# A change to a kernel

A Trainium2 kernel in raw Bass. Each change is traced through the code before it is run; then its result is given, and at the end why.

## The inputs

From the reference program:

~~~python
kernel_name = 'mk_prb_d1_jaxref_r4_6a2564'
_drawn_inputs = setup_inputs
def setup_inputs(seed: int=0):
    np.random.seed(seed)
    _w = jnp.asarray
    def _L0_attn_setup():
        import jax, jax.numpy as jnp
        import numpy as np
        B, T, D = (2, 512, 256)
        H, W = (16, 64)
        HD = D // H
        key = jax.random.key(seed)
        ks = jax.random.split(key, 5)
        s = 0.02
        return {'x': jax.random.normal(ks[0], (B, T, D), dtype=jnp.float32), 'Wqkv': jax.random.normal(ks[1], (3 * D, D), dtype=jnp.float32) * s, 'bqkv': jax.random.normal(ks[2], (3 * D,), dtype=jnp.float32) * s, 'Wo': jax.random.normal(ks[3], (D, D), dtype=jnp.float32) * s, 'bo': jax.random.normal(ks[4], (D,), dtype=jnp.float32) * s}
    _L0_attn_in = _L0_attn_setup()
    def _L0_ffn_setup():
        import jax, jax.numpy as jnp
        import numpy as np
        DIM = 256
        HIDDEN = 768
        SCALE = 1.0 / 127.0
        def _dequant(w_int, dtype):
            return w_int.astype(dtype) * jnp.asarray(SCALE, dtype)
        key = jax.random.key(seed)
        k_x, k_g, k_u, k_d = jax.random.split(key, 4)
        x = jax.random.normal(k_x, (4, 512, DIM), dtype=jnp.float32)
        w_gate = jax.random.randint(k_g, (HIDDEN, DIM), -127, 128, dtype=jnp.int32)
        w_up = jax.random.randint(k_u, (HIDDEN, DIM), -127, 128, dtype=jnp.int32)
        w_down = jax.random.randint(k_d, (DIM, HIDDEN), -127, 128, dtype=jnp.int32)
        return {'x': x, 'w_gate': w_gate, 'w_up': w_up, 'w_down': w_down}
    _L0_ffn_in = _L0_ffn_setup()
    _d = {'L0_attn_x': _L0_attn_in['x'], 'L0_attn_Wqkv': _L0_attn_in['Wqkv'], 'L0_attn_bqkv': _L0_attn_in['bqkv'], 'L0_attn_Wo': _L0_attn_in['Wo'], 'L0_attn_bo': _L0_attn_in['bo'], 'L0_ffn_w_gate': _L0_ffn_in['w_gate'], 'L0_ffn_w_up': _L0_ffn_in['w_up'], 'L0_ffn_w_down': _L0_ffn_in['w_down']}
    _x0 = _d['L0_attn_x']
    _d['L0_attn_x'] = jax.random.normal(jax.random.fold_in(jax.random.key(seed), 1), (1, 4096, 256), dtype=_x0.dtype)
    del _x0
    return _d
def setup_inputs(seed=0):
    import zlib
    import numpy as np
    out = dict(_drawn_inputs(seed))
    spreads = {}
    factors = {'L0_attn_Wqkv': 64.0, 'L0_attn_bqkv': 64.0, 'L0_attn_Wo': 64.0, 'L0_attn_bo': 64.0}
    for name, (base, spread) in spreads.items():
        noise = np.random.default_rng([zlib.crc32(name.encode()), seed]).standard_normal(out[name].shape)
        drawn = base * np.exp(spread * noise) if base else spread * noise
        out[name] = jnp.asarray(drawn.astype(out[name].dtype))
    for name, factor in factors.items():
        out[name] = (out[name] * factor).astype(out[name].dtype)
    return out
~~~

## The kernel

This version passes the check below. Parts that the changes do not touch are left out, as marked.

~~~python
from contextlib import ExitStack
import numpy as np
import concourse.bass as bass
from concourse import mybir
ALU = mybir.AluOpType
ACT = mybir.ActivationFunctionType
AX = mybir.AxisListType
F32 = mybir.dt.float32
F32R = mybir.dt.float32r
BF16 = mybir.dt.bfloat16
I32 = mybir.dt.int32
P = 128
T, D, HID = 4096, 256, 768
H, HD, W = 16, 16, 64
CH = 256
NC = T // CH
TPC = CH // P
KT = D // P
HT = HID // P
NQ = 4
QH = H // NQ
ROWS = 6 * HD + 1
VALID = 6 * HD
AUG = 112
SELR = W + 3 * H
NEG = -1.0e38
EPS = 1e-5
QSCALE = 1.0 / float(np.sqrt(HD))
WSCALE = 1.0 / 127.0
VW = HD + 1
PRODUCTS = ((0, 0), (0, 1), (0, 2), (1, 0), (1, 1), (2, 0))
WQKV, WO, WG = 0, KT * 6, KT * 6 + KT * 2
WU = WG + KT * HT
WD = WU + KT * HT
NBLK = WD + HT * 2
def head_of(g):
    return 8 * (g % 2) + g // 2
def window_mask():
    r, s = np.arange(W)[:, None], np.arange(2 * W)[None, :]
    outside = ((s < W) & (s <= r)) | ((s >= W) & (s - W > r))
    return np.where(outside, NEG, 0.0).astype(np.float32)
def shape_constants():
    bf = np.dtype("bfloat16")
    eye = np.eye(W, dtype=np.float32)
    mask = window_mask()
    sel = np.zeros((SELR, H, P), np.float32)
    sel[:W] = mask[:, None, :]
    for part in range(3):
        for g in range(H):
            sel[W + part * H + g, g, :] = 1.0
    left = np.zeros((P, W), np.float32)
    left[np.arange(P), np.arange(P) % W] = 1.0
    return {
        "ident": np.eye(P, dtype=np.float32),
        "identb": np.eye(P, dtype=np.float32).astype(bf),
        "pair": np.concatenate([eye, eye], 1).astype(bf),
        "mask4": np.tile(mask[:, None, :], (1, QH, 1)).astype(bf),
        "sel": sel.astype(bf),
        "left": left.astype(bf),
    }
def layer_program(nc, x, Wqkv, bqkv, Wo, bo, w_gate, w_up, w_down,
                  ident, identb, pair, mask4, sel, left, out):
    x_c = x.rearrange("a (c j p) d -> (a c) p j d", p=P, j=TPC)
    out_c = out.rearrange("a (c j p) d -> (a c) p j d", p=P, j=TPC)
    bqk_rows = bqkv[0:2 * D].rearrange("(m p) -> m p", p=P)
    bv_row = bqkv[2 * D:3 * D].rearrange("(a n) -> a n", a=1)
    bo_row = bo.rearrange("(a n) -> a n", a=1)
    with ExitStack() as ctx:
        def sb(name, shape, dt):
            return ctx.enter_context(nc.sbuf_tensor(name, shape, dt))
        def sem(name):
            return ctx.enter_context(nc.semaphore(name))
        def bank(name, dt=F32, n=512):
            return ctx.enter_context(nc.psum_tensor(name, [P, n], dt))
        ps_s = [bank(f"ps_s{i}") for i in range(2)]
        ps_t = [bank(f"ps_t{i}") for i in range(2)]
        ps_y = [bank(f"ps_y{i}") for i in range(2)]
        ps_d = [bank(f"ps_d{i}") for i in range(2)]
        identity = sb("identity", [P, P], F32)
        identity_b = sb("identity_b", [P, P], BF16)
        pair_eye = sb("pair_eye", [W, P], BF16)
        mask_quad = sb("mask_quad", [W, QH * P], BF16)
        mask_sel = sb("mask_sel", [SELR, H, P], BF16)
        minus_half = sb("minus_half", [P, TPC], F32)
        eps = sb("eps", [P, TPC], F32)
        one = sb("one", [P, H], F32)
        minus_one = sb("minus_one", [P, H], F32)
        bqk_in = sb("bqk_in", [4, P], F32)
# ... lines 89 to 113 left out
        parts = (q_parts[:], k_parts[:, :, :, W:W + CH])
        wide = lambda t: t.rearrange("p (m t) -> p m t", m=2)
        v_f = sb("v_f", [P, TPC * D], F32)
        v_win = sb("v_win", [P, 2, TPC, 2, 2, H, VW], BF16)
        q_aug = [sb(f"q_aug{i}", [AUG, H // 2, 2, CH], BF16) for i in range(2)]
        k_aug = [sb(f"k_aug{i}", [AUG, H // 2, 2, W + CH], BF16) for i in range(2)]
        row_max = sb("row_max", [P, 2, H], F32)
# ... lines 121 to 127 left out
        recip = sb("recip", [P, 2, QH * 2], F32)
# ... lines 129 to 141 left out
        def pairs(ap):
            return ap.bitcast(F32)
# ... lines 144 to 147 left out
        NAUG = len(aug_fills)
# ... lines 149 to 151 left out
        NSET = len(first_fills) + len(fills)
        s_ident = sem("s_ident")
        s_const = sem("s_const")
# ... lines 155 to 167 left out
        s_xin = [sem(f"s_xin{i}") for i in range(2)]
# ... lines 169 to 190 left out
        s_s = sem("s_s")
        s_max = sem("s_max")
        s_nm = sem("s_nm")
        s_mT = sem("s_mT")
# ... lines 195 to 199 left out
        s_pv = sem("s_pv")
        s_rec = sem("s_rec")
        s_y = sem("s_y")
        s_gu = sem("s_gu")
# ... lines 204 to 208 left out
        s_yT = sem("s_yT")
        s_yhi = sem("s_yhi")
        s_ylo = sem("s_ylo")
        s_out = sem("s_out")
        s_res = sem("s_res")
        s_done = [sem(f"s_done{i}") for i in range(2)]
        NCONST = 7
        QA, KA, VA = 16 * 6, 16 * 6, 16 * 3
        def wait(eng, s, count):
            if not isinstance(count, int) or count > 0:
                eng.wait_ge(s, count)
        def value(eng, count):
            if isinstance(count, int):
                return count
            register = eng.alloc_register(f"count{nc.next_id()}")
            eng.reg_mov(register, count)
            return eng.snap(register, min_val=0)
        def sweep(eng, step):
            step(0, 0)
            step(1, 1)
            with eng.Fori(1, NC // 2 - 1) as i:
                step(2 * i, 0)
                step(2 * i + 1, 1)
            step(NC - 2, 0)
            step(NC - 1, 1)
        def is_last(c, n=1):
            return isinstance(c, int) and c >= NC - n
        def is_first(c):
            return isinstance(c, int) and c == 0
        def hidden_bank(m):
            return 0 if m in (1, 3) else 1
        def slot_ahead(c, b, k):
            n = k + NQ + 1
            tile = TPC * c + n // NQ
            j = n // NQ
            if isinstance(c, int) and tile >= TPC * NC:
                return None
            return tile, j % TPC, (b if j < TPC else 1 - b), n % NQ
        max_cols_T = ps_s[1][:].bitcast(BF16)[0:SELR, 0:P]
        block = ctx.enter_context(nc.Block())
        @block.sync
        def _(sp):
            sp.dma_start(x_in[:, 0], x_c[0]).then_inc(s_xin[0], 16)
            sp.dma_start(identity[:], ident).then_inc(s_ident, 16)
            sp.dma_start(raw_qkv[:], Wqkv.rearrange("(o p) d -> p o d", p=P)).then_inc(s_raw[0], 16)
            sp.dma_start(x_in[:, 1], x_c[1]).then_inc(s_xin[1], 16)
            sp.dma_start(bqk_in[:], bqk_rows).then_inc(s_bqin, 16)
            sp.dma_start(bv[:], bv_row.partition_broadcast(P)).then_inc(s_const, 16)
            sp.dma_start(bo_rows[:], bo_row.partition_broadcast(P)).then_inc(s_const, 16)
            sp.dma_start(identity_b[:], identb).then_inc(s_const, 16)
            sp.dma_start(pair_eye[:], pair).then_inc(s_const, 16)
            sp.dma_start(mask_quad[:].rearrange("r (h s) -> r h s", h=QH), mask4).then_inc(s_const, 16)
            sp.dma_start(mask_sel[:], sel).then_inc(s_const, 16)
            sp.dma_start(max_cols[:, 0:W], left).then_inc(s_const, 16)
            sp.dma_start(raw_o[:], Wo.rearrange("(o p) d -> p o d", p=P)).then_inc(s_raw[1], 16)
            for n, w in enumerate((w_gate, w_up, w_down)):
                sp.dma_start(raw_i[:, n].rearrange("p (o d) -> p o d", d=w.shape[1]),
                             w.rearrange("(o p) d -> p o d", p=P)).then_inc(s_raw[2 + n], 16)
            def lay_out_v(c, b):
                prev = 1 - b
                c1, t1, vw = value(sp, c + 1), value(sp, 8 * (c - 1)), value(sp, VA * c)
                wait(sp, s_pv, t1)
                sp.wait_ge(s_vhi, c1)
                sp.wait_ge(s_vlo, c1)
                wait(sp, s_vwin, vw)
                sp.dma_start(v_win[W:P, b, :, :, 0], v_win[0:W, b, :, :, 1]).then_inc(s_vwin, 16)
                sp.dma_start(v_win[0:W, b, 1, :, 0], v_win[W:P, b, 0, :, 1]).then_inc(s_vwin, 16)
                sp.dma_start(v_win[0:W, b, 0, :, 0], v_win[W:P, prev, 1, :, 1]).then_inc(s_vwin, 16)
            def lay_out_qk(c, b):
                t1, q_split, k_split = value(sp, 8 * (c - 1)), value(sp, 2 * c + 1), value(sp, 2 * c + 2)
                sp.wait_ge(s_qkmid, q_split)
                sp.wait_ge(s_qklo, q_split)
                wait(sp, s_t, t1)
                if isinstance(c, int) and c < 2:
                    sp.wait_ge(s_augset, NAUG)
                for slot, (part, _) in enumerate(PRODUCTS):
                    rows = slice(slot, VALID, len(PRODUCTS))
                    sp.dma_start(q_aug[b][rows].rearrange("r h m t -> r (h m t)"),
                                 q_parts[:, part].rearrange("p m t -> p (m t)")).then_inc(s_qaug, 16)
                if isinstance(c, int) and c == 2:
                    sp.dma_start(k_aug[0][VALID:ROWS, :, :, 0:W], k_aug[1][VALID:ROWS, :, :, 0:W]).then_inc(s_open, 16)
                sp.wait_ge(s_qkmid, k_split)
                sp.wait_ge(s_qklo, k_split)
                for slot, (_, part) in enumerate(PRODUCTS):
                    rows = slice(slot, VALID, len(PRODUCTS))
                    sp.dma_start(k_aug[b][rows].rearrange("r h m t -> r (h m t)"),
                                 k_parts[:, part].rearrange("p m t -> p (m t)")).then_inc(s_kaug, 16)
            def step(c, b):
                c0, c1 = value(sp, c), value(sp, c + 1)
                if not is_last(c, 2):
                    sp.wait_ge(s_xbo, c1)
                    sp.wait_ge(s_xn, c1)
                    sp.dma_start(x_in[:, b], x_c[c + 2]).then_inc(s_xin[b], 16)
                if not is_last(c):
                    lay_out_qk(c + 1, 1 - b)
                    lay_out_v(c + 1, 1 - b)
                if not is_first(c):
                    sp.wait_ge(s_res, c0)
                    sp.dma_start(out_c[c - 1], out_rows[:, 1 - b].rearrange("p (j d) -> p j d", j=TPC)) \
                        .then_inc(s_done[1 - b], 16)
            sp.wait_ge(s_set, NSET)
            lay_out_qk(0, 0)
            lay_out_v(0, 0)
            sweep(sp, step)
            sp.wait_ge(s_res, NC)
            sp.dma_start(out_c[NC - 1], out_rows[:, 1].rearrange("p (j d) -> p j d", j=TPC)).then_inc(s_done[1], 16)
            sp.wait_ge(s_done[0], 16 * (NC // 2))
            sp.wait_ge(s_done[1], 16 * (NC // 2))
        @block.tensor
        def _(pe):
            def dense(dst, stat_hi, stat_lo, mov_hi, mov_lo, first, last):
                pairs = [(stat_hi, mov_hi), (stat_lo, mov_hi), (stat_hi, mov_lo)]
                pairs = [(a, m) for a, m in pairs if a is not None and m is not None]
                for n, (a, m) in enumerate(pairs):
                    mm = pe.matmul(dst, a, m, start=first and n == 0, stop=last and n == len(pairs) - 1,
                                   skip_group_check=True)
                return mm
            def weight_blocks():
                blocks = [(raw_qkv[:, o, k * P:(k + 1) * P], 0) for k in range(KT) for o in range(6)]
# ... lines 328 to 332 left out
                blocks += [(src[:, o, k * P:(k + 1) * P], 4) for k in range(HT) for o in range(2)]
                return blocks
            blocks = weight_blocks()
            def transpose_weights(n):
                for i in range(4):
                    src, come = blocks[4 * n + i]
                    if come < 2:
                        pe.wait_ge(s_raw[come], 16)
                    else:
                        pe.wait_ge(s_int, come - 1)
                    dst = ps_d[n % 2][:, i * P:(i + 1) * P]
                    if 4 * n + i < 6 * KT and (4 * n + i) % 6 < 4:
                        dst = dst.rearrange("p (d h) -> p h d", d=HD)
                        src = src.rearrange("p (a n) -> p a n", a=1)
                    mm = pe.transpose(dst, src, identity[:])
                mm.then_inc(s_wT, 1)
            def transpose_x(c, bank=1):
                pe.wait_ge(s_xn, c + 1)
                for k in range(KT):
                    for j in range(TPC):
                        mm = pe.transpose(ps_d[bank][:, k * CH + j * P:k * CH + (j + 1) * P],
                                          xn[:, j, k * P:(k + 1) * P], identity[:])
                mm.then_inc(s_xT, 1)
# ... lines 356 to 371 left out
            def transpose_y(c):
                pe.wait_ge(s_y, 4 * (c + 1))
                for k in range(KT):
                    for j in range(TPC):
                        mm = pe.transpose(ps_d[0][:, k * CH + j * P:k * CH + (j + 1) * P],
                                          y[:, j, k * P:(k + 1) * P], identity[:])
                mm.then_inc(s_yT, 1)
            def output(c, b, j, exact):
                dst = ps_d[0][:, j * D:(j + 1) * D]
                for k in range(KT):
                    tok = slice(k * CH + j * P, k * CH + (j + 1) * P)
                    blk = WO + k * 2
                    dense(dst, yT_hi[:, tok], yT_lo[:, tok],
                          w_hi[:, blk:blk + 2].rearrange("p a n -> p (a n)"),
                          w_lo[:, blk:blk + 2].rearrange("p a n -> p (a n)"), k == 0, False)
                for k in range(HT):
                    blk = WD + k * 2
                    tok = slice(j * P, (j + 1) * P)
                    mm = dense(dst, h_hi[:, b, k, tok], h_lo[:, b, k, tok],
                               w_hi[:, blk:blk + 2].rearrange("p a n -> p (a n)"),
                               None if exact else w_lo[:, blk:blk + 2].rearrange("p a n -> p (a n)"),
                               False, k == HT - 1)
                if j == TPC - 1:
                    mm.then_inc(s_out, 1)
            def gate_up(c, b, m, exact):
                for n, first in enumerate((WG, WU)):
                    for k in range(KT):
                        blk = first + k * HT + m
                        mm = dense(ps_d[hidden_bank(m)][:, n * CH:(n + 1) * CH], w_hi[:, blk],
                                   None if exact else w_lo[:, blk], xT_hi[:, b, k], xT_lo[:, b, k],
                                   k == 0, k == KT - 1)
                mm.then_inc(s_gu, 1)
            def scores_by_query(t, j, b, u):
                n = NQ * t + u
                wait(pe, s_max, n - 1)
                pe.matmul(ps_s[u % 2][:], pair_eye[:], mask_quad[:], start=True, stop=False, skip_group_check=True)
                for i in range(QH):
                    g = QH * u + i
                    for half in range(2):
                        tok = j * P + half * W
                        mm = pe.matmul(ps_s[u % 2][half * W:(half + 1) * W, i * P:(i + 1) * P],
                                       q_aug[b][0:ROWS, g // 2, g % 2, tok:tok + W],
                                       k_aug[b][0:ROWS, g // 2, g % 2, tok:tok + P],
                                       start=False, stop=(i == QH - 1), skip_group_check=True)
                mm.then_inc(s_s, 1)
            def transpose_max(t):
                pe.wait_ge(s_nm, 5 * (t + 1))
                pe.transpose(max_cols_T, max_cols[:], identity_b[:]).then_inc(s_mT, 1)
            def scores_by_key(t, j, b, u):
                n = NQ * t + u
                wait(pe, s_exp, n - 1)
                for i in range(QH):
                    g = QH * u + i
                    pe.matmul(ps_t[u % 2][:, i * P:(i + 1) * P], mask_sel[:, g], max_rows[:, j],
                              start=True, stop=False, skip_group_check=True)
                    for half in range(2):
                        tok = j * P + half * W
                        mm = pe.matmul(ps_t[u % 2][:, i * P + half * W:i * P + (half + 1) * W],
                                       k_aug[b][0:ROWS, g // 2, g % 2, tok:tok + P],
                                       q_aug[b][0:ROWS, g // 2, g % 2, tok:tok + W],
                                       start=False, stop=True, skip_group_check=True)
                mm.then_inc(s_t, 1)
            def weighted_v(t, j, b, u):
                n = NQ * t + u
                pe.wait_ge(s_phi, n + 1)
                pe.wait_ge(s_plo, n + 1)
                wait(pe, s_y, 2 * t - 1 + u // 2)
                dst = ps_y[u // 2]
                for i in range(QH):
                    g = QH * u + i
                    col = (g % 8) * 2 * VW
                    o = dst[:, col:col + 2 * VW].rearrange("p (a v) -> p a v", a=2)
                    hi, lo = p_hi[:, u % 2, i * P:(i + 1) * P], p_lo[:, u % 2, i * P:(i + 1) * P]
                    v_hi, v_lo = v_win[:, b, j, 0, :, head_of(g)], v_win[:, b, j, 1, :, head_of(g)]
                    pe.matmul(o, hi, v_hi, start=True, stop=False, skip_group_check=True)
                    pe.matmul(o, hi, v_lo, start=False, stop=False, skip_group_check=True)
                    mm = pe.matmul(o, lo, v_hi, start=False, stop=True, skip_group_check=True)
                mm.then_inc(s_pv, 1)
            def fillers(c, b, k, exact):
                nb = 1 - b
                if k == 0:
# ... lines 453 to 498 left out
                elif k == 6 and not is_last(c):
# ... lines 500 to 503 left out
                    gate_up(c + 1, nb, 1, exact)
                elif k == 7 and not is_last(c):
                    pe.wait_ge(s_hf, HT * c + 7)
                    gate_up(c + 1, nb, 2, exact)
                    transpose_max(TPC * c + 2)
            def step(c, b, exact):
                for k in range(TPC * NQ):
                    j, u = k // NQ, k % NQ
                    t = TPC * c + j
                    ahead = slot_ahead(c, b, k)
                    if u == 0:
                        pe.wait_ge(s_mrow, t + 1)
                    if ahead is not None:
                        if k == NQ - 1:
                            pe.wait_ge(s_qaug, QA * (c + 2))
                            pe.wait_ge(s_kaug, KA * (c + 2))
                            if is_first(c - 1):
                                pe.wait_ge(s_open, 16)
                        scores_by_query(*ahead)
                    scores_by_key(t, j, b, u)
                    fillers(c, b, k, exact)
                    if k == 1:
                        pe.wait_ge(s_vwin, VA * (c + 1))
                    if k > 0:
                        before = k - 1
                        weighted_v(TPC * c + before // NQ, before // NQ, b, before % NQ)
                    elif not is_first(c):
                        weighted_v(t - 1, 1, 1 - b, NQ - 1)
            def all_steps(exact):
                gate_up(0, 0, 0, exact)
                gate_up(0, 0, 1, exact)
                pe.wait_ge(s_hf, 1)
                gate_up(0, 0, 2, exact)
                sweep(pe, lambda c, b: step(c, b, exact))
                weighted_v(2 * NC - 1, 1, 1, NQ - 1)
                pe.wait_ge(s_hf, HT * NC)
                transpose_y(NC - 1)
                pe.wait_ge(s_yhi, NC)
                pe.wait_ge(s_ylo, NC)
                pe.wait_ge(s_hhi, HT * NC)
                pe.wait_ge(s_hlo, HT * NC)
                for j in range(TPC):
                    output(NC - 1, 1, j, exact)
            pe.wait_ge(s_ident, 16)
            for n in range(3):
# ... lines 549 to 571 left out
            for n in range(4, NBLK // 4):
# ... lines 573 to 577 left out
                transpose_weights(n)
            pe.wait_ge(s_const, 16 * NCONST)
            pe.wait_ge(s_qaug, QA)
            pe.wait_ge(s_kaug, KA)
# ... lines 582 to 587 left out
            pe.wait_ge(s_rest, 1)
            pe.matmul(ps_t[0][0:1, 0:1], rest_sum[:], ones_col[:], start=True, stop=True).then_inc(s_restps, 1)
            transpose_max(0)
            pe.wait_ge(s_rest, 2)
# ... lines 592 to 598 left out
        def _(act):
            def f32(ap):
                return ap.bitcast(F32)
            def normalise(c, b):
                act.wait_ge(s_ln, 4 * (c + 1))
                wait(act, s_xT, c)
                for j in range(TPC):
                    ins = act.activation(xn[:, j], x_in[:, b, j], ACT.Identity, scale=rstd[:, j:j + 1], bias=shift[:, j:j + 1])
                ins.then_inc(s_xn, 1)
            def x_high(c, b, bank=1):
                act.wait_ge(s_xT, c + 1)
                wait(act, s_gu, HT * (c - 1))
                act.activation(xT_hi[:, b].rearrange("p k t -> p (k t)"), ps_d[bank][:], ACT.Copy).then_inc(s_xhi, 1)
# ... lines 612 to 623 left out
            def qk_middle(c, which):
                act.wait_ge(s_qkr, 2 * c + which + 1)
                act.activation(parts[which][:, 1], wide(qk_f[:, which]), ACT.Copy).then_inc(s_qkmid, 1)
            def v_high(c, b):
                act.wait_ge(s_vf, c + 1)
                wait(act, s_pv, 8 * (c - 1))
                wait(act, s_vwin, VA * c)
                act.activation(v_win[:, b, :, 0, 1, :, 0:HD], v_f[:].rearrange("p (j h d) -> p j h d", j=TPC, h=H),
                               ACT.Copy).then_inc(s_vhi, 1)
            def y_high(c):
                act.wait_ge(s_yT, c + 1)
                wait(act, s_out, c)
                act.activation(yT_hi[:], ps_d[0][:], ACT.Copy).then_inc(s_yhi, 1)
            def exponentials(t, u):
                n = NQ * t + u
                act.wait_ge(s_t, n + 1)
                wait(act, s_plo, n - 1)
                act.activation(p_f[:, u % 2], ps_t[u % 2][:], ACT.Exp).then_inc(s_exp, 1)
            def p_high(t, u):
                n = NQ * t + u
                act.wait_ge(s_exp, n + 1)
                wait(act, s_pv, n - 1)
                act.activation(p_hi[:, u % 2], p_f[:, u % 2], ACT.Copy).then_inc(s_phi, 1)
            def gate_tanh(c, m):
                act.wait_ge(s_gu, HT * c + m + 1)
                wait(act, s_gt, HT * c + m - 1)
                src = ps_d[hidden_bank(m)]
                act.activation(tanh_g[:, m % 2], src[:, 0:CH], ACT.Tanh, scale=0.5 * WSCALE).then_inc(s_tanh, 1)
            def h_high(c, b, m):
                act.wait_ge(s_hf, HT * c + m + 1)
                wait(act, s_out, c - 1)
                act.activation(h_hi[:, b, m], h_f[:, m % 2], ACT.Copy).then_inc(s_hhi, 1)
            def max_out(t, j):
                act.wait_ge(s_mT, t + 1)
                wait(act, s_t, NQ * (t - 1))
                act.activation(max_rows[:, j], max_cols_T, ACT.Copy).then_inc(s_mrow, 1)
            def step(c, b):
                nb = 1 - b
                for k in range(TPC * NQ):
                    j, u = k // NQ, k % NQ
                    t = TPC * c + j
                    exponentials(t, u)
                    if u == NQ - 1 and not (is_last(c) and j == 1):
                        max_out(t + 1, 1 - j)
                    p_high(t, u)
                    if k < 4:
                        h_high(c, b, k + 2)
                    elif k >= 6 and not is_last(c):
                        h_high(c + 1, nb, k - 6)
                    if k == 2 and not is_first(c):
                        y_high(c - 1)
                    elif k in (4, 5) and not is_last(c, 2):
                        qk_out(c + 2, k - 4, bank=5 - k)
                    if k < 3:
                        gate_tanh(c, k + 3)
                    elif k >= 5 and not is_last(c):
                        gate_tanh(c + 1, k - 5)
                    if k == 1 and not is_last(c):
                        v_high(c + 1, nb)
                    elif k in (5, 6) and not is_last(c, 2):
                        qk_middle(c + 2, k - 5)
                    if k == 2 and not is_last(c, 2):
                        normalise(c + 2, b)
                    elif k == 3 and not is_last(c, 2):
                        x_high(c + 2, b)
            def weights_high(n):
                act.wait_ge(s_wT, n + 1)
                act.activation(w_hi[:, 4 * n:4 * n + 4].rearrange("p a n -> p (a n)"), ps_d[n % 2][:],
                               ACT.Copy).then_inc(s_whi, 1)
# ... lines 693 to 721 left out
            max_out(0, 0)
            gate_tanh(0, 0)
            h_high(0, 0, 0)
            gate_tanh(0, 1)
            h_high(0, 0, 1)
            gate_tanh(0, 2)
            sweep(act, step)
            y_high(NC - 1)
        @block.vector
        def _(dve):
            def f32(ap):
                return ap.bitcast(F32)
            def moments(c, b):
                dve.wait_ge(s_xin[b], 16 * ((c - b) // 2 + 1) if isinstance(c, int) else 8 * (c - b) + 16)
                wait(dve, s_ln, 4 * c)
                for j in range(TPC):
                    ins = dve.bn_stats(stats[:, j], x_in[:, b, j])
                ins.then_inc(s_stats, 1)
            def mean_and_variance(c):
                for j in range(TPC):
                    ins = dve.bn_aggr(meanvar[:, j], stats[:, j])
                ins.then_inc(s_mv, 1)
            def x_low(c, b, bank=1):
                dve.wait_ge(s_xhi, c + 1)
                dve.tensor_tensor(xT_lo[:, b].rearrange("p k t -> p (k t)"), ps_d[bank][:],
                                  f32(xT_hi[:, b].rearrange("p k t -> p (k t)")), ALU.subtract).then_inc(s_xlo, 1)
            def v_out(c, bank=1):
                dve.wait_ge(s_proj, 3 * c + 3)
                if is_first(c):
                    dve.wait_ge(s_const, 16 * NCONST)
                wait(dve, s_vlo, c)
                dve.tensor_tensor(v_f[:].rearrange("p (j n) -> p j n", j=TPC), ps_d[bank][:].rearrange("p (j n) -> p j n", j=TPC),
                                  bv[:].rearrange("p (a n) -> p a n", a=1).to_broadcast([P, TPC, D]), ALU.add).then_inc(s_vf, 1)
            def halo(c):
                dve.wait_ge(s_kaug, KA * c)
                dve.tensor_copy(k_parts[:, :, :, 0:W], k_parts[:, :, :, CH:CH + W]).then_inc(s_halo, 1)
            def y_low(c):
                dve.wait_ge(s_yhi, c + 1)
                dve.tensor_tensor(yT_lo[:], ps_d[0][:], f32(yT_hi[:]), ALU.subtract).then_inc(s_ylo, 1)
            def residual(c, b):
                dve.wait_ge(s_out, c + 1)
                dve.wait_ge(s_xbo, c + 1)
                wait(dve, s_done[b], 16 * ((c - b) // 2) if isinstance(c, int) else 8 * (c - b))
                dve.tensor_tensor(out_rows[:, b], ps_d[0][:], x_bo[:, b].rearrange("p j d -> p (j d)"), ALU.add).then_inc(s_res, 1)
            def maxima(t, j, u):
                n = NQ * t + u
                dve.wait_ge(s_s, n + 1)
                if u == 0:
                    wait(dve, s_nm, 5 * (t - 1))
                dve.tensor_reduce(row_max[:, j, QH * u:QH * u + QH], ps_s[u % 2][:].rearrange("p (h s) -> p h s", h=QH),
                                  AX.X, ALU.max).then_inc(s_max, 1)
            def p_low(t, u):
                n = NQ * t + u
                dve.wait_ge(s_phi, n + 1)
                dve.tensor_tensor(p_lo[:, u % 2], p_f[:, u % 2], p_hi[:, u % 2], ALU.subtract).then_inc(s_plo, 1)
            def hidden(c, m):
                dve.wait_ge(s_tanh, HT * c + m + 1)
                src = ps_d[hidden_bank(m)]
                dve.scalar_tensor_tensor(tanh_g[:, m % 2], tanh_g[:, m % 2], 1.0, src[:, 0:CH], ALU.add, ALU.mult).then_inc(s_gt, 1)
                dve.wait_ge(s_gt, HT * c + m + 1)
                wait(dve, s_hhi, HT * c + m - 1)
                wait(dve, s_hlo, HT * c + m - 1)
                dve.scalar_tensor_tensor(h_f[:, m % 2], tanh_g[:, m % 2], 0.5 * WSCALE ** 3, src[:, CH:2 * CH],
                                         ALU.mult, ALU.mult).then_inc(s_hf, 1)
            def normalise_y(c, t, j, n8):
                dve.wait_ge(s_pv, NQ * t + 2 * n8 + 2)
                if n8 == 0 and j == 0:
                    wait(dve, s_yT, c)
                v = ps_y[n8][:, 0:8 * 2 * VW].rearrange("p (h m a v) -> p h m a v", h=4, m=2, a=2)
                for half in range(2):
                    rows = slice(half * W, (half + 1) * W)
                    ins = dve.reciprocal(recip[rows, n8].rearrange("p (h m) -> p h m", m=2), v[rows, :, :, half, HD])
                ins.then_inc(s_rec, 1)
                dve.wait_ge(s_rec, 2 * t + n8 + 1)
                for half in range(2):
                    rows = slice(half * W, (half + 1) * W)
                    dst = y[rows, j].rearrange("p (m h d) -> p h m d", m=2, h=8)[:, 4 * n8:4 * n8 + 4]
                    r = recip[rows, n8].rearrange("p (h m a) -> p h m a", m=2, a=1).to_broadcast([W, 4, 2, HD])
                    ins = dve.tensor_tensor(dst, v[rows, :, :, half, 0:HD], r, ALU.mult)
                ins.then_inc(s_y, 1)
            def step(c, b):
                nb = 1 - b
                for k in range(TPC * NQ):
                    j, u = k // NQ, k % NQ
                    t = TPC * c + j
                    if k > 0:
                        p_low(TPC * c + (k - 1) // NQ, (k - 1) % NQ)
                    elif not is_first(c):
                        p_low(t - 1, NQ - 1)
                    ahead = slot_ahead(c, b, k)
                    if ahead is not None:
                        maxima(ahead[0], ahead[1], ahead[3])
                    if k == 1 and not is_first(c):
                        normalise_y(c - 1, t - 1, 1, 1)
                    elif k in (3, 7):
                        normalise_y(c, t, j, 0)
                    elif k == 5:
                        normalise_y(c, t - 1, 0, 1)
                    if k == 0:
                        hidden(c, 3)
                        if not is_last(c):
                            v_out(c + 1)
                        if not is_last(c, 2):
                            moments(c + 2, b)
                    elif k == 1:
                        if not is_last(c, 2):
                            dve.wait_ge(s_stats, c + 3)
                        hidden(c, 4)
                        if not is_last(c, 2):
                            mean_and_variance(c + 2)
                    elif k == 2:
                        if not is_first(c):
                            y_low(c - 1)
                        hidden(c, 5)
                    elif k == 3 and not is_last(c, 2):
                        x_low(c + 2, b)
                    elif k == 4:
                        if not is_first(c):
                            residual(c - 1, nb)
                        if not is_last(c, 2):
                            halo(c + 2)
                    elif k >= 6 and not is_last(c):
                        if k == 6:
                            hidden(c + 1, 0)
                        hidden(c + 1, k - 5)
            def weights_low(n):
                dve.wait_ge(s_whi, n + 1)
                span = slice(4 * n, 4 * n + 4)
                dve.tensor_tensor(w_lo[:, span].rearrange("p a n -> p (a n)"), ps_d[n % 2][:],
                                  f32(w_hi[:, span].rearrange("p a n -> p (a n)")), ALU.subtract).then_inc(s_wlo, 1)
# ... lines 852 to 872 left out
            maxima(1, 1, 0)
            dve.wait_ge(s_restps, 1)
            dve.tensor_copy(rest_total[:], ps_t[0][0:1, 0:1]).then_inc(s_rest, 1)
            hidden(0, 0)
            hidden(0, 1)
            hidden(0, 2)
            sweep(dve, step)
            p_low(2 * NC - 1, NQ - 1)
            normalise_y(NC - 1, 2 * NC - 1, 1, 1)
            y_low(NC - 1)
            residual(NC - 1, 1)
        @block.gpsimd
        def _(pool):
            def scale_and_shift(c, b):
                pool.wait_ge(s_mv, c + 1)
                wait(pool, s_xn, c)
                pool.tensor_tensor(var_eps[:], meanvar[:, :, 1], eps[:], ALU.add).then_inc(s_ln, 1)
                pool.tensor_tensor(neg_mean[:], meanvar[:, :, 0], minus_one[:, 0:TPC], ALU.mult).then_inc(s_ln, 1)
                pool.wait_ge(s_ln, 4 * c + 2)
                pool.tensor_tensor(rstd[:], var_eps[:], minus_half[:], ALU.pow).then_inc(s_ln, 1)
                pool.wait_ge(s_ln, 4 * c + 3)
                pool.tensor_tensor(shift[:], neg_mean[:], rstd[:], ALU.mult).then_inc(s_ln, 1)
            def qk_rest(c, which):
                pool.wait_ge(s_qkhi, 4 * c + 2 * which + 2)
                pool.wait_ge(s_qkf, 4 * c + 2 * which + 2)
                pool.tensor_tensor(wide(qk_f[:, which]), wide(qk_f[:, which]), parts[which][:, 0], ALU.subtract).then_inc(s_qkr, 1)
            def qk_low(c, which):
                pool.wait_ge(s_qkmid, 2 * c + which + 1)
                pool.tensor_tensor(parts[which][:, 2], wide(qk_f[:, which]), parts[which][:, 1], ALU.subtract).then_inc(s_qklo, 1)
            def v_low(c, b):
                pool.wait_ge(s_vhi, c + 1)
                pool.tensor_tensor(v_win[:, b, :, 1, 1, :, 0:HD], v_f[:].rearrange("p (j h d) -> p j h d", j=TPC, h=H),
                                   v_win[:, b, :, 0, 1, :, 0:HD], ALU.subtract).then_inc(s_vlo, 1)
            def add_bo(c, b):
                pool.wait_ge(s_xin[b], 16 * ((c - b) // 2 + 1) if isinstance(c, int) else 8 * (c - b) + 16)
                wait(pool, s_res, c - 1)
                pool.tensor_tensor(x_bo[:, b], x_in[:, b],
                                   bo_rows[:].rearrange("p (a n) -> p a n", a=1).to_broadcast([P, TPC, D]), ALU.add).then_inc(s_xbo, 1)
            def h_low(c, b, m):
                pool.wait_ge(s_hhi, HT * c + m + 1)
                pool.tensor_tensor(h_lo[:, b, m], h_f[:, m % 2], h_hi[:, b, m].bitcast(F32), ALU.subtract).then_inc(s_hlo, 1)
            def max_parts(t, j):
                base = 5 * t
                pool.wait_ge(s_max, NQ * (t + 1))
                wait(pool, s_mT, t)
                parts = [max_cols[:, W + H * n:W + H * (n + 1)] for n in range(3)]
                pool.tensor_tensor(neg_max[:], row_max[:, j], minus_one[:], ALU.mult).then_inc(s_nm, 1)
                pool.tensor_tensor(parts[0], row_max[:, j], minus_one[:], ALU.mult).then_inc(s_nm, 1)
                pool.wait_ge(s_nm, base + 2)
                pool.tensor_tensor(neg_max_rest[:], neg_max[:], parts[0], ALU.subtract).then_inc(s_nm, 1)
                pool.wait_ge(s_nm, base + 3)
                pool.tensor_tensor(parts[1], neg_max_rest[:], one[:], ALU.mult).then_inc(s_nm, 1)
                pool.wait_ge(s_nm, base + 4)
                pool.tensor_tensor(parts[2], neg_max_rest[:], parts[1], ALU.subtract).then_inc(s_nm, 1)
            def step(c, b):
                h_low(c, b, 2)
                if not is_last(c, 2):
                    scale_and_shift(c + 2, b)
                max_parts(TPC * c + 1, 1)
                h_low(c, b, 3)
                if not is_last(c):
                    v_low(c + 1, 1 - b)
                h_low(c, b, 4)
                h_low(c, b, 5)
                if not is_last(c, 2):
                    qk_rest(c + 2, 0)
                if not is_last(c):
                    add_bo(c + 1, 1 - b)
                if not is_last(c, 2):
                    qk_rest(c + 2, 1)
                    qk_low(c + 2, 0)
                if not is_last(c):
                    max_parts(TPC * c + 2, 0)
                    h_low(c + 1, 1 - b, 0)
                if not is_last(c, 2):
                    qk_low(c + 2, 1)
                if not is_last(c):
                    h_low(c + 1, 1 - b, 1)
            def fill(n, tile, first_value):
                wait(pool, s_set, n)
                pool.memset(tile, first_value).then_inc(s_set, 1)
            for n, (tile, first_value) in enumerate(first_fills):
                fill(n, tile, first_value)
            pool.wait_ge(s_set, len(first_fills))
            scale_and_shift(0, 0)
            pool.wait_ge(s_ln, 4)
            for n, (tile, first_value) in enumerate(fills):
                fill(len(first_fills) + n, tile, first_value)
            pool.wait_ge(s_set, NSET)
            scale_and_shift(1, 1)
            pool.wait_ge(s_ln, 8)
            for n, (tile, first_value) in enumerate(aug_fills[0:2]):
                if n > 0:
                    pool.wait_ge(s_augset, n)
                pool.memset(tile, first_value).then_inc(s_augset, 1)
            pool.wait_ge(s_augset, 2)
            qk_rest(0, 0)
# ... lines 970 to 973 left out
            pool.wait_ge(s_vlo, 1)
            for n, (tile, first_value) in enumerate(aug_fills[2:]):
                pool.wait_ge(s_augset, 2 + n)
                pool.memset(tile, first_value).then_inc(s_augset, 1)
            pool.wait_ge(s_augset, NAUG)
            qk_rest(1, 0)
            qk_rest(1, 1)
            qk_low(1, 0)
            qk_low(1, 1)
            pool.wait_ge(s_const, 16 * NCONST)
            add_bo(0, 0)
            max_parts(0, 0)
            h_low(0, 0, 0)
            h_low(0, 0, 1)
            sweep(pool, step)
_INS = ["L0_attn_x", "L0_attn_Wqkv", "L0_attn_bqkv", "L0_attn_Wo", "L0_attn_bo",
        "L0_ffn_w_gate", "L0_ffn_w_up", "L0_ffn_w_down"]
def kernel(**inputs):
    import concourse.bacc as bacc
    from concourse.bass_utils import run_bass_kernel_spmd
    nc = bacc.Bacc("TRN2", target_bir_lowering=False, num_devices=1)
    arrays, args = {}, []
    named = {name: np.ascontiguousarray(inputs[name]) for name in _INS} | shape_constants()
    for name, a in named.items():
        arrays[f"in_{name}"] = a
        args.append(nc.dram_tensor(f"in_{name}", a.shape, mybir.dt.from_np(a.dtype), kind="ExternalInput").ap())
    out = nc.dram_tensor("out_rows_dram", (1, T, D), F32, kind="ExternalOutput").ap()
    layer_program(nc, *args, out)
    r = run_bass_kernel_spmd(nc, [arrays], core_ids=[0])
    return r.results[0]["out_rows_dram"]
~~~

## The check

Each version is built for the chip and then run in the instruction-level simulator with its race detector on. The run must end, and the outputs must be finite and agree with the reference within bounds. A version can fail by a data race, a semaphore race, a deadlock, NaN or inf, wrong values, a read of memory that it has not written, or a refusal by the build. The simulator fills memory that was never written with NaN and refuses most reads of bytes that still belong to an earlier tile. The race detector takes semaphore waits and drains, with what follows from them, as order. Queue order serves between TensorE's matmuls and transposes, except in the row-tile case below; on another engine it does not order a compute instruction's write after an earlier compute instruction's read, whatever the distance. It also counts as data races, when nothing orders them, two engines on one PSUM bank and 32-partition quadrant, reads included; two matmuls from different row tiles of one tiling mode into one bank and quadrant; and two Pool instructions in which different Q7 cores both read or both write the same 16 partitions, the cores being counted from each operand's start partition. A wait on an engine's compute instruction covers its earlier compute instructions. Most reads of SBUF or PSUM bytes last written under another tensor's name are refused, padding included.

## Change 1, to the kernel above

~~~diff
--- before.py
+++ after.py
@@ -41,7 +41,6 @@
     return np.where(outside, NEG, 0.0).astype(np.float32)
 def shape_constants():
     bf = np.dtype("bfloat16")
-    eye = np.eye(W, dtype=np.float32)
     mask = window_mask()
     sel = np.zeros((SELR, H, P), np.float32)
     sel[:W] = mask[:, None, :]
@@ -53,13 +52,12 @@
     return {
         "ident": np.eye(P, dtype=np.float32),
         "identb": np.eye(P, dtype=np.float32).astype(bf),
-        "pair": np.concatenate([eye, eye], 1).astype(bf),
-        "mask4": np.tile(mask[:, None, :], (1, QH, 1)).astype(bf),
+        "mask2": np.concatenate([mask, mask], 0),
         "sel": sel.astype(bf),
         "left": left.astype(bf),
     }
 def layer_program(nc, x, Wqkv, bqkv, Wo, bo, w_gate, w_up, w_down,
-                  ident, identb, pair, mask4, sel, left, out):
+                  ident, identb, mask2, sel, left, out):
     x_c = x.rearrange("a (c j p) d -> (a c) p j d", p=P, j=TPC)
     out_c = out.rearrange("a (c j p) d -> (a c) p j d", p=P, j=TPC)
     bqk_rows = bqkv[0:2 * D].rearrange("(m p) -> m p", p=P)
@@ -78,8 +76,8 @@
         ps_d = [bank(f"ps_d{i}") for i in range(2)]
         identity = sb("identity", [P, P], F32)
         identity_b = sb("identity_b", [P, P], BF16)
-        pair_eye = sb("pair_eye", [W, P], BF16)
-        mask_quad = sb("mask_quad", [W, QH * P], BF16)
+        mask_rows = sb("mask_rows", [P, P], F32)
+        masked = sb("masked", [P, 2, QH, P], BF16)
         mask_sel = sb("mask_sel", [SELR, H, P], BF16)
         minus_half = sb("minus_half", [P, TPC], F32)
         eps = sb("eps", [P, TPC], F32)
@@ -212,36 +210,25 @@
         s_out = sem("s_out")
         s_res = sem("s_res")
         s_done = [sem(f"s_done{i}") for i in range(2)]
-        NCONST = 7
+        NCONST = 6
         QA, KA, VA = 16 * 6, 16 * 6, 16 * 3
         def wait(eng, s, count):
-            if not isinstance(count, int) or count > 0:
+            if count > 0:
                 eng.wait_ge(s, count)
-        def value(eng, count):
-            if isinstance(count, int):
-                return count
-            register = eng.alloc_register(f"count{nc.next_id()}")
-            eng.reg_mov(register, count)
-            return eng.snap(register, min_val=0)
-        def sweep(eng, step):
-            step(0, 0)
-            step(1, 1)
-            with eng.Fori(1, NC // 2 - 1) as i:
-                step(2 * i, 0)
-                step(2 * i + 1, 1)
-            step(NC - 2, 0)
-            step(NC - 1, 1)
+        def sweep(step):
+            for c in range(NC):
+                step(c, c % 2)
         def is_last(c, n=1):
-            return isinstance(c, int) and c >= NC - n
+            return c >= NC - n
         def is_first(c):
-            return isinstance(c, int) and c == 0
+            return c == 0
         def hidden_bank(m):
             return 0 if m in (1, 3) else 1
         def slot_ahead(c, b, k):
             n = k + NQ + 1
             tile = TPC * c + n // NQ
             j = n // NQ
-            if isinstance(c, int) and tile >= TPC * NC:
+            if tile >= TPC * NC:
                 return None
             return tile, j % TPC, (b if j < TPC else 1 - b), n % NQ
         max_cols_T = ps_s[1][:].bitcast(BF16)[0:SELR, 0:P]
@@ -256,8 +243,7 @@
             sp.dma_start(bv[:], bv_row.partition_broadcast(P)).then_inc(s_const, 16)
             sp.dma_start(bo_rows[:], bo_row.partition_broadcast(P)).then_inc(s_const, 16)
             sp.dma_start(identity_b[:], identb).then_inc(s_const, 16)
-            sp.dma_start(pair_eye[:], pair).then_inc(s_const, 16)
-            sp.dma_start(mask_quad[:].rearrange("r (h s) -> r h s", h=QH), mask4).then_inc(s_const, 16)
+            sp.dma_start(mask_rows[:], mask2).then_inc(s_const, 16)
             sp.dma_start(mask_sel[:], sel).then_inc(s_const, 16)
             sp.dma_start(max_cols[:, 0:W], left).then_inc(s_const, 16)
             sp.dma_start(raw_o[:], Wo.rearrange("(o p) d -> p o d", p=P)).then_inc(s_raw[1], 16)
@@ -266,7 +252,7 @@
                              w.rearrange("(o p) d -> p o d", p=P)).then_inc(s_raw[2 + n], 16)
             def lay_out_v(c, b):
                 prev = 1 - b
-                c1, t1, vw = value(sp, c + 1), value(sp, 8 * (c - 1)), value(sp, VA * c)
+                c1, t1, vw = c + 1, 8 * (c - 1), VA * c
                 wait(sp, s_pv, t1)
                 sp.wait_ge(s_vhi, c1)
                 sp.wait_ge(s_vlo, c1)
@@ -275,17 +261,17 @@
                 sp.dma_start(v_win[0:W, b, 1, :, 0], v_win[W:P, b, 0, :, 1]).then_inc(s_vwin, 16)
                 sp.dma_start(v_win[0:W, b, 0, :, 0], v_win[W:P, prev, 1, :, 1]).then_inc(s_vwin, 16)
             def lay_out_qk(c, b):
-                t1, q_split, k_split = value(sp, 8 * (c - 1)), value(sp, 2 * c + 1), value(sp, 2 * c + 2)
+                t1, q_split, k_split = 8 * (c - 1), 2 * c + 1, 2 * c + 2
                 sp.wait_ge(s_qkmid, q_split)
                 sp.wait_ge(s_qklo, q_split)
                 wait(sp, s_t, t1)
-                if isinstance(c, int) and c < 2:
+                if c < 2:
                     sp.wait_ge(s_augset, NAUG)
                 for slot, (part, _) in enumerate(PRODUCTS):
                     rows = slice(slot, VALID, len(PRODUCTS))
                     sp.dma_start(q_aug[b][rows].rearrange("r h m t -> r (h m t)"),
                                  q_parts[:, part].rearrange("p m t -> p (m t)")).then_inc(s_qaug, 16)
-                if isinstance(c, int) and c == 2:
+                if c == 2:
                     sp.dma_start(k_aug[0][VALID:ROWS, :, :, 0:W], k_aug[1][VALID:ROWS, :, :, 0:W]).then_inc(s_open, 16)
                 sp.wait_ge(s_qkmid, k_split)
                 sp.wait_ge(s_qklo, k_split)
@@ -294,7 +280,7 @@
                     sp.dma_start(k_aug[b][rows].rearrange("r h m t -> r (h m t)"),
                                  k_parts[:, part].rearrange("p m t -> p (m t)")).then_inc(s_kaug, 16)
             def step(c, b):
-                c0, c1 = value(sp, c), value(sp, c + 1)
+                c0, c1 = c, c + 1
                 if not is_last(c, 2):
                     sp.wait_ge(s_xbo, c1)
                     sp.wait_ge(s_xn, c1)
@@ -309,7 +295,7 @@
             sp.wait_ge(s_set, NSET)
             lay_out_qk(0, 0)
             lay_out_v(0, 0)
-            sweep(sp, step)
+            sweep(step)
             sp.wait_ge(s_res, NC)
             sp.dma_start(out_c[NC - 1], out_rows[:, 1].rearrange("p (j d) -> p j d", j=TPC)).then_inc(s_done[1], 16)
             sp.wait_ge(s_done[0], 16 * (NC // 2))
@@ -404,7 +390,6 @@
             def scores_by_query(t, j, b, u):
                 n = NQ * t + u
                 wait(pe, s_max, n - 1)
-                pe.matmul(ps_s[u % 2][:], pair_eye[:], mask_quad[:], start=True, stop=False, skip_group_check=True)
                 for i in range(QH):
                     g = QH * u + i
                     for half in range(2):
@@ -412,7 +397,7 @@
                         mm = pe.matmul(ps_s[u % 2][half * W:(half + 1) * W, i * P:(i + 1) * P],
                                        q_aug[b][0:ROWS, g // 2, g % 2, tok:tok + W],
                                        k_aug[b][0:ROWS, g // 2, g % 2, tok:tok + P],
-                                       start=False, stop=(i == QH - 1), skip_group_check=True)
+                                       start=True, stop=True, skip_group_check=True)
                 mm.then_inc(s_s, 1)
             def transpose_max(t):
                 pe.wait_ge(s_nm, 5 * (t + 1))
@@ -534,7 +519,7 @@
                 gate_up(0, 0, 1, exact)
                 pe.wait_ge(s_hf, 1)
                 gate_up(0, 0, 2, exact)
-                sweep(pe, lambda c, b: step(c, b, exact))
+                sweep(lambda c, b: step(c, b, exact))
                 weighted_v(2 * NC - 1, 1, 1, NQ - 1)
                 pe.wait_ge(s_hf, HT * NC)
                 transpose_y(NC - 1)
@@ -725,14 +710,14 @@
             gate_tanh(0, 1)
             h_high(0, 0, 1)
             gate_tanh(0, 2)
-            sweep(act, step)
+            sweep(step)
             y_high(NC - 1)
         @block.vector
         def _(dve):
             def f32(ap):
                 return ap.bitcast(F32)
             def moments(c, b):
-                dve.wait_ge(s_xin[b], 16 * ((c - b) // 2 + 1) if isinstance(c, int) else 8 * (c - b) + 16)
+                dve.wait_ge(s_xin[b], 16 * ((c - b) // 2 + 1))
                 wait(dve, s_ln, 4 * c)
                 for j in range(TPC):
                     ins = dve.bn_stats(stats[:, j], x_in[:, b, j])
@@ -761,15 +746,18 @@
             def residual(c, b):
                 dve.wait_ge(s_out, c + 1)
                 dve.wait_ge(s_xbo, c + 1)
-                wait(dve, s_done[b], 16 * ((c - b) // 2) if isinstance(c, int) else 8 * (c - b))
+                wait(dve, s_done[b], 16 * ((c - b) // 2))
                 dve.tensor_tensor(out_rows[:, b], ps_d[0][:], x_bo[:, b].rearrange("p j d -> p (j d)"), ALU.add).then_inc(s_res, 1)
             def maxima(t, j, u):
                 n = NQ * t + u
                 dve.wait_ge(s_s, n + 1)
                 if u == 0:
                     wait(dve, s_nm, 5 * (t - 1))
-                dve.tensor_reduce(row_max[:, j, QH * u:QH * u + QH], ps_s[u % 2][:].rearrange("p (h s) -> p h s", h=QH),
-                                  AX.X, ALU.max).then_inc(s_max, 1)
+                for i in range(QH):
+                    g = QH * u + i
+                    ins = dve.tensor_tensor_reduce(masked[:, u % 2, i], ps_s[u % 2][:, i * P:(i + 1) * P], mask_rows[:],
+                                                   1.0, 2.0 * NEG, ALU.add, ALU.max, row_max[:, j, g:g + 1])
+                ins.then_inc(s_max, 1)
             def p_low(t, u):
                 n = NQ * t + u
                 dve.wait_ge(s_phi, n + 1)
@@ -788,10 +776,7 @@
                 if n8 == 0 and j == 0:
                     wait(dve, s_yT, c)
                 v = ps_y[n8][:, 0:8 * 2 * VW].rearrange("p (h m a v) -> p h m a v", h=4, m=2, a=2)
-                for half in range(2):
-                    rows = slice(half * W, (half + 1) * W)
-                    ins = dve.reciprocal(recip[rows, n8].rearrange("p (h m) -> p h m", m=2), v[rows, :, :, half, HD])
-                ins.then_inc(s_rec, 1)
+                dve.reciprocal(recip[:, n8].rearrange("p (h m) -> p h m", m=2), v[:, :, :, 0, HD]).then_inc(s_rec, 1)
                 dve.wait_ge(s_rec, 2 * t + n8 + 1)
                 for half in range(2):
                     rows = slice(half * W, (half + 1) * W)
@@ -876,7 +861,7 @@
             hidden(0, 0)
             hidden(0, 1)
             hidden(0, 2)
-            sweep(dve, step)
+            sweep(step)
             p_low(2 * NC - 1, NQ - 1)
             normalise_y(NC - 1, 2 * NC - 1, 1, 1)
             y_low(NC - 1)
@@ -904,7 +889,7 @@
                 pool.tensor_tensor(v_win[:, b, :, 1, 1, :, 0:HD], v_f[:].rearrange("p (j h d) -> p j h d", j=TPC, h=H),
                                    v_win[:, b, :, 0, 1, :, 0:HD], ALU.subtract).then_inc(s_vlo, 1)
             def add_bo(c, b):
-                pool.wait_ge(s_xin[b], 16 * ((c - b) // 2 + 1) if isinstance(c, int) else 8 * (c - b) + 16)
+                pool.wait_ge(s_xin[b], 16 * ((c - b) // 2 + 1))
                 wait(pool, s_res, c - 1)
                 pool.tensor_tensor(x_bo[:, b], x_in[:, b],
                                    bo_rows[:].rearrange("p (a n) -> p a n", a=1).to_broadcast([P, TPC, D]), ALU.add).then_inc(s_xbo, 1)
@@ -985,7 +970,7 @@
             max_parts(0, 0)
             h_low(0, 0, 0)
             h_low(0, 0, 1)
-            sweep(pool, step)
+            sweep(step)
 _INS = ["L0_attn_x", "L0_attn_Wqkv", "L0_attn_bqkv", "L0_attn_Wo", "L0_attn_bo",
         "L0_ffn_w_gate", "L0_ffn_w_up", "L0_ffn_w_down"]
 def kernel(**inputs):
~~~

### Trace

1. The diff, in its order.
 - `shape_constants`: `eye`, `pair` and `mask4` go; `mask2`, [128,128] fp32, arrives.
 - The `layer_program` signature changes to match.
 - SBUF: `pair_eye` and `mask_quad` go; `mask_rows` [P,P] F32 and `masked` [P,2,QH,P] BF16 arrive.
 - `NCONST` goes from 7 to 6. `value` is removed, `sweep` is unrolled, and `wait`, `is_last`, `is_first` and `slot_ahead` lose their int tests.
 - SP: one mask DMA replaces two; counts become plain ints.
 - `scores_by_query`: the mask matmul is removed and score matmuls use `start=True, stop=True` into `ps_s`.
 - `sweep` calls lose their engine argument; `moments`, `residual` and `add_bo` lose the symbolic branch.
 - `maxima`: four `tensor_tensor_reduce` replace one `tensor_reduce`.
 - `normalise_y`: one reciprocal over 128 partitions reads index 0 of the window axis.

2. Constants. `s_const` is raised by `bv`, `bo_rows`, `identity_b`, `mask_rows`, `mask_sel` and `max_cols`: 6 × 16 = 96 = `16 * NCONST`. `eye` fed only `pair`. The dictionary order ident, identb, mask2, sel, left matches the signature. SBUF gains 512 + 2048 bytes per partition and loses 256 + 1024, a net 1280. The total cannot be formed from the printed lines.

3. Unrolling. `sweep` now calls `step(c, c % 2)` for c = 0..15. The old one ran 0, 1, then 2i and 2i+1 for i = 1..6 (presumably 2..13), then 14 and 15, with the same buffer parity. For c = 2..13, `is_last(c, 2)` is False, as it was for a symbolic c. `c == 2` in `lay_out_qk` is met once, from `step(1, 1)`, as before. `is_first(c - 1)` is true only at c = 1. In `moments`, c = 6, b = 0 gives 16·4 = 64, and the symbolic form gave 8·6+16 = 64. In `residual`, c = 7, b = 1 gives 48 both ways. `slot_ahead(15, 1, 3)` gives n = 8, tile 32, so None. No schedule count moves.

4. Mask values. The removed matmul gave row p the value `mask[p % 64, s]` for each head. `np.concatenate([mask, mask], 0)` gives the same on 128 rows. The add now happens on VectorE in fp32. Could a padding key overflow? The padding row of `k_aug` is filled in omitted lines; if it gives about -1e38, the sum is -2e38, inside fp32 and bf16 range. The start value `2.0 * NEG` is -2e38, below any real score, and each query row has at least its own unmasked diagonal key. The maximum comes out finite and equal in meaning.

5. PSUM bits in `scores_by_query`. Could `start=True` for head i clear what head i-1 left? The Trainium skill's PSUM page says the start flag clears the written bits of the bank on the quadrants written, not the data. Each of the eight matmuls (4 heads × 2 halves) is a whole product over 97 rows with disjoint output, and none accumulates later. Columns 0..511 on partitions 0..63 and 64..127 are all overwritten, the earlier `max_cols_T` transpose bytes in `ps_s[1]` included. The flags are harmless.

6. Bank sharing of `ps_s`. `scores_by_query` n waits `s_max` ≥ n-1, so maxima n-2 has finished. The increment sits on the last of four reductions and covers the earlier three. Example n = 9: `s_max` ≥ 8 means slots 0..7 are done, and slot 7 was the last score slot on bank 1. `transpose_max(t)` waits `s_nm` ≥ 5(t+1), and `max_parts(t)` waits `s_max` ≥ 4(t+1), so all bank 1 reads of tile t are over. ScalarE's `max_out` read is followed by PE's `s_mrow` ≥ t+1 at u = 0, ahead of the slot with u = 1. The removed matmul carried no increment, so no wait is stranded.

7. New access `masked`. Slot n writes half n % 2, last written by slot n-2. Is the rewrite ordered? DVE waits `s_s` ≥ n+1, raised after PE waited `s_max` ≥ n-1, which covers slot n-2. That chain orders it. Nobody reads `masked`. Within one slot the four writes and the four `row_max` columns are disjoint.

8. `row_max` against Pool. At u = 0, DVE waits `s_nm` ≥ 5(t-1), so `max_parts(t-2)` on the same `j` is complete. Pool's `s_max` ≥ 4(t+1) covers all sixteen column writes of a tile.

9. First read of `mask_rows`. DVE shows no direct wait in `maxima`. PE waits `s_const` ≥ 96 before the scores of the prologue as far as the printed order shows (lines 582 to 587 are left out), and DVE's `s_s` wait inherits it. `v_out(0)` also makes DVE wait for 96. The DMA has landed by then.

10. Operand legality. `tensor_tensor_reduce` takes one PSUM input and one SBUF input, both fp32; the PSUM page permits at most one PSUM tensor input. The elementwise output is bf16 in SBUF and the accumulator is fp32 `row_max`, so the maximum is not narrowed. The arguments read as output, two inputs, scale, initial value, two operations and accumulator. The Trainium skill does not give this builder signature.

11. Reciprocal. Rows 64..127 formerly used window index 1, now index 0. Does column `HD` differ? Each output is the sum over key rows of p times the ones column. Both windows multiply the same `p_hi` and `p_lo`, so the denominators agree wherever column `HD` of `v_win` is equal in both windows. `lay_out_v` copies whole `VW` rows, ones column included. The delicate tile is 0: window 0 rows 0..63 come from `v_win[W:P, 1, 1, :, 1]`, not yet written by `v_high`. `v_high` writes only `0:HD`, so that slot's column `HD` must hold its fill for chunk 1 as well. The fill lines are omitted, but SP waits `s_set` ≥ NSET before copying and no printed engine writes that column later. Ones there give rows 64..127 the right sum over real tokens 0..63.

12. `recip` reuse. The reciprocal for (t, n8) waits `s_pv`, and PE's `weighted_v` waited `s_y` ≥ 2t-1+n8, so the last read of `recip[:, n8]`, in tile t-1, is finished. `s_rec` still gains one per call and the wait is 2t+n8+1.

13. Weighing. Counts, banks and reuse close on printed waits. The riskiest new access is reading window 0's ones column for the upper queries of tile 0; the `sp.wait_ge(s_set, NSET)` ahead of the full-width copy closes it. Residual doubt lies in the omitted fills and in the builder's acceptance of the fused reduction. The forecast is a pass.

Verdict before the run: it passes the check (chance of passing: 85 in 100).

### Result

The version passed the check. It also gave the right result on a Trainium2 chip.

## Why change 1 passed

A near version failed with a data race:

~~~text
RaceCondition: Single-core race (core 0)
WRITE(masked) without proper synchronization with prior op WRITE(masked) which is DVE instruction #29, but this WRITE is only synchronized with DVE instructions through #26.
Prior Instruction I-7305 : DVE TENSOR_TENSOR_REDUCE_ADD_MAX wait:S[s_s]>=1 out=[dt.float32@masked_set:[[128, 128], [1, 128]], dt.float32@row_max_set:[[32, 128], [1, 1]]] in=[dt.float32@ps_s0_set:[[512, 128], [1, 128]], dt.float32@mask_rows_set:[[128, 128], [1, 128]], -200000000000000000000000000000000000000, 1] isa_opcode=174 verify=True op_name=TENSOR_TENSOR_REDUCE_ADD_MAX rd1_en=True subdim=0 shape=CustomDveShape.TTSS imm2=0.0 row=1 perf_max=0 stateful=False 
[cut]
~~~

From that version to this one (the hunks that bear on the fault; 16 others are left out):

~~~diff
--- before.py
+++ after.py
@@ -79,5 +78,5 @@
         identity_b = sb("identity_b", [P, P], BF16)
         mask_rows = sb("mask_rows", [P, P], F32)
-        masked = sb("masked", [P, P], F32)
+        masked = sb("masked", [P, 2, QH, P], BF16)
         mask_sel = sb("mask_sel", [SELR, H, P], BF16)
         minus_half = sb("minus_half", [P, TPC], F32)
@@ -768,6 +756,6 @@
                 for i in range(QH):
                     g = QH * u + i
-                    ins = dve.tensor_tensor_reduce(masked[:], ps_s[u % 2][:, i * P:(i + 1) * P], mask_rows[:], 1.0, 2.0 * NEG,
-                                                   ALU.add, ALU.max, row_max[:, j, g:g + 1])
+                    ins = dve.tensor_tensor_reduce(masked[:, u % 2, i], ps_s[u % 2][:, i * P:(i + 1) * P], mask_rows[:],
+                                                   1.0, 2.0 * NEG, ALU.add, ALU.max, row_max[:, j, g:g + 1])
                 ins.then_inc(s_max, 1)
             def p_low(t, u):
~~~

The easiest place to break was the new scratch output of the reduction. In `maxima`, four `tensor_tensor_reduce` instructions run in a row on VectorE with no wait between them, and the checker does not take queue order there as order between two writes.

Here each writes its own block, `masked[:, u % 2, i]`, and its own column `row_max[:, j, g:g + 1]`. A block returns only in slot n+2. DVE then waits `s_s` ≥ n+3, which PE raises after `wait(pe, s_max, n - 1)` evaluated for n+2, that is `s_max` ≥ n+1. That count is raised by the last reduction of slot n and covers its earlier three.

The near version had `masked = sb("masked", [P, P], F32)` and wrote `masked[:]` every time. Its message names a WRITE against a prior WRITE of `masked`, DVE instruction #29, with order only through #26. The prior instruction carries `wait:S[s_s]>=1` and reads `ps_s0`, so it belongs to slot 0. The later write is not named; it is likely the reduction for the next head. The `[P, 2, QH, P]` shape and its index remove that overlap. The deciding rule comes from the stated check and the message. `masked` is never read, so whether the near version harms a chip is not shown; it was not run there.

The trace in hindsight. Step 7 decided it: disjoint blocks inside a slot, and the `s_max` to `s_s` chain across slots. Step 13 nevertheless called the ones column the riskiest access, while the near failure lay in `masked`. Recounted: net 1280 bytes; 6 × 16 = 96; tile 32 in `slot_ahead(15, 1, 3)`; `s_y` ≥ 2t-1+n8 is exactly the count after tile t-1's `normalise_y` call for that n8.

Step 9 rested on left-out prologue lines, the call of `v_out(0)` and its place before the first `maxima` among them. Steps 4 and 11 rested on left-out fills. Step 10 guessed the builder's argument order. The pass settles these doubts for the check, and the chip run gave the right result.

To carry over. When one VectorE reduction becomes several fused ones that also write an elementwise output, check that even an output nobody reads has its own bytes per instruction, and that a semaphore chain covers each reuse.
